# A change to a kernel

A Trainium2 kernel in raw Bass. Each change is traced through the code before it is run; then its result is given, and at the end why.

## The inputs

From the reference program:

~~~python
kernel_name = 'mk_xattn_ffn_d1_seqx_r2_a9c83a'
_drawn_inputs = setup_inputs
def setup_inputs(seed: int=0):
    np.random.seed(seed)
    _w = jnp.asarray
    def _rec_inputs():
        import jax
        import jax.numpy as jnp
        _rk = jax.random.key(seed)
        x = -7.109e-05 + 0.9999 * jax.random.normal(jax.random.fold_in(_rk, 1), (8, 224, 2048), jnp.float32)
        _lenS = 224 - jax.random.randint(jax.random.fold_in(_rk, 7), (8,), 0, max(1, 224 // 4) + 1, jnp.int32)
        _lenS2 = 750 - jax.random.randint(jax.random.fold_in(_rk, 8), (8,), 0, max(1, 750 // 4) + 1, jnp.int32)
        _ctx_4096P = jax.random.normal(jax.random.fold_in(_rk, 11), (8, 16, 2048), jnp.float32)
        _ctx_4096c = jax.random.dirichlet(jax.random.fold_in(_rk, 511), 0.3 * jnp.ones((16,), jnp.float32), (8, 750))
        _ctx_4096t = jnp.einsum('bsk,bkd->bsd', _ctx_4096c, _ctx_4096P)
        _ctx_4096t = _ctx_4096t * jax.lax.rsqrt(jnp.mean(jnp.square(_ctx_4096t)) + 1e-12) * 0.953939
        ctx_4096 = -0.00010331 + 0.999899 * (_ctx_4096t + 0.3 * jax.random.normal(jax.random.fold_in(_rk, 611), (8, 750, 2048), jnp.float32))
        return (x, ctx_4096)
    x, ctx_4096 = _rec_inputs()
    def _L0_xattn_setup():
        import jax, jax.numpy as jnp
        import numpy as np
        key = jax.random.key(seed)
        k1, k2 = jax.random.split(key)
        B, Lq, Lk, D = (16, 512, 1024, 2048)
        query = jax.random.normal(k1, (B, Lq, D), dtype=jnp.float32)
        key_t = jax.random.normal(k2, (B, Lk, D), dtype=jnp.float32)
        return {'query': query, 'key': key_t}
    _L0_xattn_all = _L0_xattn_setup()
    _L0_xattn_in = {k: v for k, v in _L0_xattn_all.items() if k in ()}
    del _L0_xattn_all
    def _L0_ffn_setup():
        import jax, jax.numpy as jnp
        import numpy as np
        TOP_K = 2
        SCALING = 32.0 / 64.0
        key = jax.random.key(seed)
        ks = jax.random.split(key, 6)
        Bsz, S, Din, Dout, R, E = (4, 1024, 2048, 2048, 64, 16)
        x = jax.random.normal(ks[0], (Bsz, S, Din), dtype=jnp.float32)
        base_w = jax.random.normal(ks[1], (Dout, Din), dtype=jnp.float32) * 0.02
        base_b = jax.random.normal(ks[2], (Dout,), dtype=jnp.float32) * 0.02
        A = jax.random.normal(ks[3], (R, Din), dtype=jnp.float32) * (1.0 / np.sqrt(Din))
        B = jax.random.normal(ks[4], (E, Dout, R), dtype=jnp.float32) * 0.02
        router_w = jax.random.normal(ks[5], (E, Din), dtype=jnp.float32) * 0.02
        return {'x': x, 'base_w': base_w, 'base_b': base_b, 'A': A, 'B': B, 'router_w': router_w}
    _L0_ffn_all = _L0_ffn_setup()
    _L0_ffn_in = {k: v for k, v in _L0_ffn_all.items() if k in ('base_w', 'base_b', 'A', 'B', 'router_w')}
    del _L0_ffn_all
    return {'x': x, 'ctx_4096': ctx_4096, 'L0_ffn_base_w': _L0_ffn_in['base_w'], 'L0_ffn_base_b': _L0_ffn_in['base_b'], 'L0_ffn_A': _L0_ffn_in['A'], 'L0_ffn_B': _L0_ffn_in['B'], 'L0_ffn_router_w': _L0_ffn_in['router_w']}
def setup_inputs(seed=0):
    import zlib
    import numpy as np
    out = dict(_drawn_inputs(seed))
    spreads = {}
    factors = {'L0_ffn_base_b': 5.508}
    for name, (base, spread) in spreads.items():
        noise = np.random.default_rng([zlib.crc32(name.encode()), seed]).standard_normal(out[name].shape)
        drawn = base * np.exp(spread * noise) if base else spread * noise
        out[name] = jnp.asarray(drawn.astype(out[name].dtype))
    for name, factor in factors.items():
        out[name] = (out[name] * factor).astype(out[name].dtype)
    return out
~~~

## The kernel

This version passes the check below. Parts that the changes do not touch are left out, as marked.

~~~python
# ... lines 1 to 3 stand in the diff
ALU = mybir.AluOpType
ACT = mybir.ActivationFunctionType
AX = mybir.AxisListType
F32 = mybir.dt.float32
F32R = mybir.dt.float32r
P = 128
BANK = 512
EPS = 1e-5
TOP_EPS = 1e-6
SCALING = 0.5
STATS = 6
def as_f32(ap):
    return ap.bitcast(F32)
def at_least(eng, sem, value):
    if isinstance(value, int) and value <= 0:
        return
    eng.wait_ge(sem, value)
# ... lines 21 to 24 left out
GT_AT = (18, 20)
NEXT_AT = (21, 22)
# ... lines 27 to 30 left out
def build_identity(pool, ident, sem):
    pool.memset(ident[:, :], 0.0).then_inc(sem, 1)
# ... lines 33 to 42 stand in the diff
    NT = -(-LK // P)
    FULL = LK // P
    REST = LK - FULL * P
    CH = D // BANK
    RE = R + E
    G = R * E
# ... lines 49 to 51 left out
    T = NB * LQ
# ... lines 53 to 58 left out
    PK = 4
    NP = K // PK
    BP = KB // PK
# ... lines 62 to 66 left out
    x2_d = nc.dram_tensor("x2_scratch", [T, D], F32).ap()
    xT_d = nc.dram_tensor("xT_scratch", [P, KD, T], F32).ap()
    gT_d = nc.dram_tensor("gT_scratch", [P, KG, T], F32).ap()
    out = out.rearrange("b s d -> (b s) d")
    x_v = x.rearrange("b (q p) d -> b p q d", p=QT)
    x2_v = x2_d.rearrange("(b q p) d -> b p q d", q=NQ, p=QT)
    NX = KD // 4
# ... lines 74 to 92 stand in the diff
        of = {name: [j for j in jobs if j[0] in kinds] for name, jobs in JOBS.items()}
        before = 0
        for name in JOBS:
            if name == stage:
                break
            before += TIMES[name] * len(of[name])
        n = of[stage].index(job)
# ... lines 100 to 102 left out
    def job_no(stage, b, name, n=0):
        return number(stage, b, (name, n), {j[0] for jobs in JOBS.values() for j in jobs})
    def act_no(stage, b, name, n=0):
        return number(stage, b, (name, n), BY_ACT)
    def slot_of(stage, name, n=0):
        return JOBS[stage].index((name, n)) % 2
# ... lines 109 to 114 stand in the diff
        gated = sb("gated", [QT, NQ, G])
        gT_st = sb("gT_st", [P, KG, LQ])
        hT = sb("hT", [RE, LQ])
        hn = sb("hn", [QT, NQ, RE])
        st1 = sb("st1", [QT, NQ, CH, STATS])
        st2 = sb("st2", [QT, NQ, CH, STATS])
        mv1 = sb("mv1", [QT, NQ, 2])
        mv2 = sb("mv2", [QT, NQ, 2])
        ve1 = sb("ve1", [QT, NQ])
        ve2 = sb("ve2", [QT, NQ])
        rs1 = sb("rs1", [QT, NQ])
        rs2 = sb("rs2", [QT, NQ])
        nb1 = sb("nb1", [QT, NQ])
        nb2 = sb("nb2", [QT, NQ])
        mhalf = sb("mhalf", [QT, NQ])
        nmax = sb("nmax", [QT, NQ])
        rsum = sb("rsum", [QT, NQ])
        rinv = sb("rinv", [QT, NQ])
# ... lines 133 to 156 stand in the diff
        a_raw = sb("a_raw", [P, K, P])
        piece = sb("piece", [P, RING, OT, PK * P])
        ax_h[0] = sb("ax_h0", [P, KW, P], F32R)
        ax_l[0] = sb("ax_l0", [P, KW, P], F32R)
        res = sb("res", [P, 2, BANK])
        bias_b = sb("bias_b", [P, BANK])
# ... lines 163 to 173 left out
        work = stack.enter_context(nc.psum_tensor("work", [P, 2, 2 * BANK], F32))
        def place(stage, name, n=0):
# ... lines 176 to 187 left out
        def w_bank(c, k):
            if isinstance(c, int) and c == 0 and k < FIRST_W:
                return work[:, k // 2, (k % 2) * BANK:(k % 2 + 1) * BANK]
            return wT[:, k % WB, :]
# ... lines 192 to 197 stand in the diff
        xres_loaded = sem("xres_loaded")
        filled = sem("filled")
        high_done = sem("high_done")
        drained = sem("drained")
        score_step = sem("score_step")
        scores_done = sem("scores_done")
# ... lines 204 to 207 left out
        val_ready = sem("val_ready")
        val_used = sem("val_used")
# ... lines 210 to 212 left out
        x2_done = sem("x2_done")
        x2_stored = sem("x2_stored")
        stat1, aggr1, var1, rstd1, bias1 = (sem(f"ln1_{n}") for n in ("stats", "aggr", "var", "rstd", "bias"))
        stat2, aggr2, var2, rstd2, bias2 = (sem(f"ln2_{n}") for n in ("stats", "aggr", "var", "rstd", "bias"))
        ln1_done = sem("ln1_done")
        ln2_done = sem("ln2_done")
# ... lines 219 to 235 left out
        bias_loaded = sem("bias_loaded")
        res_ready = sem("res_ready")
# ... lines 238 to 243 stand in the diff
            total = 16 * sum(LOADS[j] for j in mine)
            return c * total + 16 * sum(LOADS[j] for j in mine if j <= p)
        def load_piece(eng, c, p):
            s = p % RING
            if p >= BP:
                cols = slice((p - BP) * PK * P, (p - BP + 1) * PK * P)
                src = W[bass.ds(c * BANK, BANK), cols].rearrange("(o p) i -> p o i", p=P)
                eng.dma_start(piece[:, s, :, :], src).then_inc(piece_loaded[s], 16)
            else:
                for o in range(OT):
                    src = Bw[p * EP:(p + 1) * EP, bass.ds(c * BANK + o * P, P), :].rearrange("e p r -> p e r")
                    dst = piece[:, s, o, :].rearrange("p (e r) -> p e r", e=EP)
                    eng.dma_start(dst, src).then_inc(piece_loaded[s], 16)
# ... lines 257 to 261 left out
        block = stack.enter_context(nc.Block())
        @block.sync
# ... lines 264 to 286 stand in the diff
                        sp.wait_ge(xT_stored, (NB - 2) * 16)
                        sp.wait_ge(gT_stored, (NB - 2) * 16)
# ... lines 289 to 292 left out
                if last:
                    done = (CH - 1) * BANK
                    sp.wait_ge(x2_done, b * (NQ * CH) + NQ * (CH - 1))
                    sp.dma_start(x2_v[b][:, :, 0:done], x2[:, :, 0:done]).then_inc(x2_stored, 16)
                if stage != "first":
                    store_gT(b - 1, drained_gT=job_no(stage, b, "gT", NG - 1) + 1)
                sp.wait_ge(x2_done, (b + 1) * (NQ * CH))
                sp.dma_start(x2_v[b][:, :, done:D], x2[:, :, done:D]).then_inc(x2_stored, 16)
            def store_xT(b):
                sp.wait_ge(xT_staged, (b + 1) * NX)
                sp.dma_start(xT_d[:, :, bass.ds(b * LQ, LQ)], xT_st[:, :, :]).then_inc(xT_stored, 16)
            def store_gT(b, drained_gT):
                sp.wait_ge(drained, drained_gT)
                sp.dma_start(gT_d[:, :, bass.ds(b * LQ, LQ)], gT_st[:, :, :]).then_inc(gT_stored, 16)
# ... lines 307 to 312 left out
            def load_res(c, t, par, half):
                at_least(sp, out_stored[par], half * 16)
                sp.dma_start(res[:, par, :], x2_d[bass.ds(t * P, P), bass.ds(c * BANK, BANK)]).then_inc(
# ... lines 316 to 339 left out
                with sp.Fori(1, TT // 2) as i:
                    pair(c, i)
# ... lines 342 to 353 stand in the diff
            one(NB - 1, "last")
            load_piece(sp, 0, RING - 1)
# ... lines 356 to 366 left out
            store_gT(NB - 1, drained_gT=job_no("tail", NB, "gT", NG - 1) + 1)
# ... lines 368 to 373 left out
            chunk(NC - 1, False)
        @block.tensor
# ... lines 376 to 423 stand in the diff
                if stage != "pre":
                    take(job_no(stage, b, name, n))
                for i in range(4):
                    k = 4 * n + i
                    for q in range(NQ):
                        at = (i // 2) * BANK + (i % 2) * LQ + q * QT
# ... lines 430 to 451 stand in the diff
                    pe.matmul(out, ar_h[:, k, :], nT_h[:, k, :], start=(k == 0), stop=False)
                    pe.matmul(out, ar_h[:, k, :], nT_l[:, k, :], start=False, stop=False)
                    last = pe.matmul(out, ar_l[:, k, :], nT_h[:, k, :], start=False, stop=(k == KD - 1))
                if hi == KD:
                    last.then_inc(filled, 1)
            def x2T_of(stage, b, of, src, groups=range(NX)):
                pe.wait_ge(ln2_done, (of + 1) * NQ)
                for n in groups:
                    transpose_rows(stage, b, "x2T", src, n)
            def hidden_back(stage, b):
                take(job_no(stage, b, "hN"))
                pe.wait_ge(drained, job_no(stage, b, "hid") + 1)
                slot = slot_of(stage, "hN")
# ... lines 465 to 467 left out
                last.then_inc(filled, 1)
            def exps_T(stage, b):
                for q in range(NQ):
                    pe.wait_ge(exp_done, b * NQ + q + 1)
                    take(job_no(stage, b, "eT", q))
                    slot = slot_of(stage, "eT", q)
                    for t in range(NT):
                        at = (t // 3) * BANK + (t % 3) * QT
                        last = pe.transpose(work[:, slot, at:at + QT],
                                            prob[:, q, t * P:(t + 1) * P], ident[0:QT, 0:QT])
                    last.then_inc(filled, 1)
            def outputs_of(stage, b):
# ... lines 480 to 489 stand in the diff
                        if e in GT_AT:
                            pe.wait_ge(gated_done, b * NQ)
                            transpose_rows(stage, b, "gT", gated, GT_AT.index(e))
                    if stage == "last" and e in FIRST_W_AT:
                        for k in range(2):
                            transpose_weights(0, 2 * FIRST_W_AT.index(e) + k)
                    if stage != "last" and e in QT_AT:
                        pe.wait_ge(ln1_done, b * NQ + NQ)
                        transpose_rows(stage, b, "qT", xn, QT_AT.index(e))
                    if t == 0 and c >= 2:
                        pe.wait_ge(x2_done, b * (NQ * CH) + NQ * (c - 1))
                    pe.wait_ge(val_ready, b * (CH * NT) + e + 1)
# ... lines 502 to 508 stand in the diff
                    last.then_inc(val_used, 1)
            def one(b, stage):
                scores_of(b, stage)
                if stage != "first":
                    x2T_of(stage, b, b - 1, x2, (NX - 1,))
# ... lines 514 to 522 left out
            def transpose_weights(c, k):
# ... lines 524 to 526 left out
                if isinstance(c, int) and c == 0 and k < FIRST_W:
                    pe.wait_ge(drained, job_no("last", NB - 1, "gT", k // 2) + 1)
                elif isinstance(c, int) and c == 0 and k < FIRST_W + WB:
                    pe.wait_ge(x2_done, NB * NQ * CH)
# ... lines 531 to 536 left out
            def start_tile(g):
                if isinstance(g, int) and g < 2:
                    pe.wait_ge(x2_done, (NB - 1) * (NQ * CH) + NQ * (CH - 1))
# ... lines 540 to 606 left out
        def _(act):
            def high(stage, b, name, n, out, cols, width):
# ... lines 609 to 624 stand in the diff
                               scale=rstd[:, 0:1]).then_inc(sem_done, 1)
            def normalise(out, tile, q, rstd, bias, sem_done):
                act.activation(out[:, q, :], tile[:, q, :], ACT.Identity, bias=bias[:, q:q + 1],
                               scale=rstd[:, q:q + 1]).then_inc(sem_done, 1)
# ... lines 629 to 635 stand in the diff
                act.activation(prob[:, q, 0:LK], all_scores(q), ACT.Exp, bias=nmax[:, q:q + 1],
                               scale=1.0, accum_out=rsum[:, q:q + 1]).then_inc(exp_done, 1)
            def routing_exp(of):
# ... lines 639 to 656 stand in the diff
                exponentials(b, 1)
                for q in range(NQ):
                    high(stage, b, "eT", q, eT_h[:, q, :, :].rearrange("p (k i) c -> p k (i c)", k=2), 2, 3 * QT)
# ... lines 660 to 662 left out
                for e in range(NR, CH * NT):
# ... lines 664 to 666 left out
                    if stage != "last" and e in LN1_AT:
                        if e == LN1_AT[0]:
                            act.wait_ge(bias1, b + 2)
                        normalise(xn, xn, LN1_AT.index(e), rs1, nb1, ln1_done)
                    if stage != "first" and e == ROUTE_EXP_AT:
                        routing_exp(b - 1)
                    if stage != "last" and e - 3 in QT_AT:
                        n = QT_AT.index(e - 3)
# ... lines 675 to 686 stand in the diff
            def split_g(g, par):
                act.wait_ge(ag_loaded, g * 16 + 16)
                act.activation(ag_h[par][:, :, :], a_raw[:, 0:KB, :], ACT.Copy).then_inc(ag_high, 1)
            def split_x(g, par, parts=range(XP)):
                act.wait_ge(ax_loaded, g * 16 + 16)
                for i in parts:
                    part = slice(4 * i, 4 * i + 4)
                    act.activation(ax_h[par][:, part, :], a_raw[:, KB:K, :][:, part, :],
                                   ACT.Copy).then_inc(ax_high, 1)
# ... lines 696 to 700 left out
            def store(c, t, par):
                act.wait_ge(out_ready, c * TT + t + 1)
                act.dma_start(out[bass.ds(t * P, P), bass.ds(c * BANK, BANK)], res[:, par, :]).then_inc(
# ... lines 704 to 743 left out
            def over_nT():
                act.wait_ge(xT_staged, NB * NX)
# ... lines 746 to 756 left out
            act.wait_ge(val_ready, NB * CH * NT)
            for k in range(FIRST_W):
                weight_high(0, k)
            act.wait_ge(val_used, NB * CH * NT)
# ... lines 761 to 776 left out
        def _(dve):
            def low(stage, b, name, n, high_part, low_part, cols, width):
# ... lines 779 to 797 stand in the diff
            def aggregate(st, mv, sem_aggr):
                for q in range(NQ):
                    dve.bn_aggr(mv[:, q, :], st[:, q, :, :].rearrange("p c s -> p (c s)")).then_inc(sem_aggr, 1)
            def variance(mv, ve, sem_aggr, sem_var, n):
                dve.wait_ge(sem_aggr, n * NQ + NQ)
                dve.tensor_scalar(ve[:, :], mv[:, :, 1], EPS, None, ALU.add).then_inc(sem_var, 1)
            def shift(mv, rs, nb, sem_rstd, sem_bias, n):
# ... lines 805 to 807 left out
            def row_max(b):
                for q in range(NQ):
                    dve.wait_ge(scores_done, b * NQ + q + 1)
                    dve.reduce_max(nmax[:, q:q + 1], all_scores(q), AX.X,
                                   negate=True).then_inc(max_ready, 1)
            def residual(b, c):
# ... lines 814 to 818 left out
                dve.wait_ge(val_used, b * (CH * NT) + (c + 1) * NT)
                for q in range(NQ):
                    cols = slice(c * BANK, (c + 1) * BANK)
                    dve.scalar_tensor_tensor(x2[:, q, cols], scores[0:QT, (c + 1) % 2, q * BANK:(q + 1) * BANK],
                                             rinv[:, q:q + 1], x2[:, q, cols], ALU.mult,
                                             ALU.add).then_inc(x2_done, 1)
            def hidden_out(stage, b):
                dve.wait_ge(filled, job_no(stage, b, "hid") + 1)
                dve.tensor_copy(hT[:, :], hid_place(stage)).then_inc(drained, 1)
            def hidden_back(stage, b):
                dve.wait_ge(filled, job_no(stage, b, "hN") + 1)
                dve.tensor_copy(hn[:, :, :].rearrange("p q r -> p (q r)"),
                                work[0:QT, slot_of(stage, "hN"), 0:NQ * RE]).then_inc(drained, 1)
# ... lines 832 to 863 left out
            def run_route(stage, b, of, lo, hi):
                steps = route_steps(stage, b, of)
                assert len(steps) == ROUTE
                for n in range(lo, hi):
                    if n == 0:
                        dve.wait_ge(drained, job_no(stage, b, "hN") + 1)
                    else:
                        dve.wait_ge(route, of * ROUTE + n)
                    if n == 2:
                        dve.wait_ge(rexp_done, of + 1)
                    steps[n]().then_inc(route, 1)
            def gated_T(stage, b, of, n):
                if n == 0:
                    at_least(dve, gT_stored, of * 16)
                dve.wait_ge(filled, job_no(stage, b, "gT", n) + 1)
                src = work[:, slot_of(stage, "gT", n), :].rearrange("p (k c) -> p k c", k=2)[:, :, 0:2 * LQ]
                dve.tensor_copy(four_blocks(gT_st, n), src).then_inc(drained, 1)
# ... lines 881 to 917 stand in the diff
                for q in range(NQ):
                    three = lambda tile: tile[:, q, :, :].rearrange("p (k i) c -> p k (i c)", k=2)
                    low(stage, b, "eT", q, three(eT_h), three(eT_l), 2, 3 * QT)
                if old:
                    hidden_out(stage, b)
                for e in range(NR, CH * NT):
                    value_low(b, e)
                    c, t = e // NT, e % NT
                    if old and e == HN_AT + 3:
                        hidden_back(stage, b)
                    if old and e in ROUTE_AT:
                        run_route(stage, b, b - 1, *ROUTE_AT[e])
                    if new and e - 3 in QT_AT:
                        n = QT_AT.index(e - 3)
# ... lines 932 to 940 stand in the diff
                        if t == 4:
                            dve.wait_ge(x2_done, b * (NQ * CH) + c * NQ)
                        stats(x2, st2, stat2, (t - 4) * CH + c - 1)
                if not new:
# ... lines 945 to 952 stand in the diff
                dve.tensor_tensor(w_hl[:, k, 1, :], w_bank(c, k), as_f32(w_hl[:, k, 0, :]),
                                  ALU.subtract).then_inc(w_ready, 1)
            def split_low(g, par, parts=range(XP)):
                for i in parts:
                    dve.wait_ge(ax_high, g * XP + i + 1)
                    part = slice(4 * i, 4 * i + 4)
                    dve.tensor_tensor(ax_l[par][:, part, :], a_raw[:, KB:K, :][:, part, :],
                                      as_f32(ax_h[par][:, part, :]), ALU.subtract).then_inc(ax_low, 1)
# ... lines 961 to 964 left out
            def chunk(c, more, hooks):
# ... lines 966 to 985 left out
                finish(g0 + TT - 2, 0)
                if more:
# ... lines 988 to 994 stand in the diff
            for c in range(CH):
                dve.wait_ge(x_first[c], 16)
                for q in range(NQ):
                    stats(xn, st1, stat1, q * CH + c)
            dve.wait_ge(stat1, NQ * CH)
            aggregate(st1, mv1, aggr1)
            variance(mv1, ve1, aggr1, var1, 0)
            shift(mv1, rs1, nb1, rstd1, bias1, 0)
            dve.wait_ge(bias1, 1)
            for i in range(CH):
                cols = slice(i * BANK, (i + 1) * BANK)
                dve.tensor_scalar(xn[:, 0, cols], xn[:, 0, cols], rs1[:, 0:1], nb1[:, 0:1], ALU.mult,
                                  ALU.add).then_inc(ln1_first[0], 1)
            for n in range(NX):
                low("pre", 0, "qT", n, four_blocks(nT_h, n), four_blocks(nT_l, n), 2, 2 * LQ)
            dve.wait_ge(consts_ready, 2 + E)
            one(0, "first")
            with dve.Fori(1, NB - 1) as b:
                one(b, "mid")
            one(NB - 1, "last")
            def last_stats():
                dve.wait_ge(x2_done, NB * NQ * CH)
                for q in range(NQ):
                    stats(x2, st2, stat2, q * CH + CH - 1)
                dve.wait_ge(stat2, NB * NQ * CH)
# ... lines 1020 to 1052 left out
        def _(pool):
# ... lines 1054 to 1056 left out
            def normalise_second(tile, rstd, bias, sem_done):
                for i in range(CH):
                    cols = slice(i * BANK, (i + 1) * BANK)
                    pool.tensor_scalar(tile[:, 1, cols], tile[:, 1, cols], rstd[:, 1:2], bias[:, 1:2], ALU.mult,
                                       ALU.add).then_inc(sem_done, 1)
            def stage_xT(stage, b, of):
                if not (isinstance(of, int) and of == 0):
                    at_least(pool, xT_stored, of * 16)
                for n in range(NX):
                    pool.wait_ge(drained, job_no(stage, b, "x2T", n) + 1)
# ... lines 1067 to 1069 left out
            def gate(of):
                pool.wait_ge(route, of * ROUTE + ROUTE)
# ... lines 1072 to 1076 left out
            def split_low(g, par):
                pool.wait_ge(ag_high, g + 1)
                pool.tensor_tensor(ag_l[par][:, :, :], a_raw[:, 0:KB, :], as_f32(ag_h[par][:, :, :]),
                                   ALU.subtract).then_inc(ag_low, 1)
# ... lines 1081 to 1115 left out
            with pool.Fori(1, TT // 2) as i:
                pair(0, i)
# ... lines 1118 to 1134 stand in the diff
        dt = _mybir.dt.from_np(_np.dtype(dtype))
        args.append(nc.dram_tensor(f"out_{i}_dram", shape, dt, kind="ExternalOutput").ap())
    xattn_ffn_kernel(nc, *args)
# ... lines 1138 to 1140 left out
~~~

## The check

Each version is built for the chip and then run in the instruction-level simulator with its race detector on. The run must end, and the outputs must be finite and agree with the reference within bounds. A version can fail by a data race, a semaphore race, a deadlock, NaN or inf, wrong values, a read of memory that it has not written, or a refusal by the build. The simulator fills memory that was never written with NaN and refuses most reads of bytes that still belong to an earlier tile.

## Change 1, to the kernel above

~~~diff
--- before.py
+++ after.py
@@ -1,3 +1,4 @@
+import math
 from contextlib import ExitStack
 import concourse.bass as bass
 from concourse import mybir
@@ -33,10 +34,10 @@
     pool.wait_ge(sem, 1)
     pool.affine_select(out=ident[:, :], in_=ident[:, :], compare_op=ALU.not_equal, fill=1.0, base=0,
                        pattern=[[-1, P]], channel_multiplier=1).then_inc(sem, 1)
-def xattn_ffn_kernel(nc, x, ctx, W, bias, A, Bw, router, out):
+def xattn_ffn_kernel(nc, x, ctx, W, bias, Bw, ctxT, arT, out):
     NB, LQ, D = x.shape
     LK = ctx.shape[1]
-    R, E = A.shape[0], router.shape[0]
+    E, R = Bw.shape[0], Bw.shape[2]
     QT = LQ // 2
     NQ = 2
     KD = D // P
@@ -74,19 +75,22 @@
     NG = KG // 4
     def group(name, n):
         return [(name, i) for i in range(n)]
-    X2T_AFTER = (KD - 3, KD - 2, KD - 1)
-    BEFORE = [j for k in range(KD) for j in [("ctxT", k)] +
-              ([("x2T", X2T_AFTER.index(k))] if k in X2T_AFTER else [])] + [("x2T", NX - 1)]
+    CP = 2
+    NPC = KD // CP
+    LR = 4
+    HR = 2
+    X2T_BEFORE = (NPC - 3, NPC - 2, NPC - 1)
+    BEFORE = group("x2T", NX)
     HID_EARLY = KD - 7
     OLD = [("hid", 0), ("hN", 0)]
     JOBS = {
         "pre": group("qT", NX),
-        "first": group("ctxT", KD) + group("eT", NQ) + group("qT", NX) + group("arT", 2),
+        "first": group("eT", NQ) + group("qT", NX),
         "mid": BEFORE + group("eT", NQ) + OLD + group("qT", NX) + group("gT", NG),
         "last": BEFORE + group("eT", NQ) + OLD + group("gT", NG),
         "tail": group("x2T", NX) + OLD + group("gT", NG),
     }
-    BY_ACT = ("arT", "qT", "ctxT", "x2T", "eT")
+    BY_ACT = ("qT", "x2T", "eT")
     TIMES = {"pre": 1, "first": 1, "mid": NB - 2, "last": 1, "tail": 1}
     assert all(len(jobs) % 2 == 0 for jobs in JOBS.values())
     def number(stage, b, job, kinds):
@@ -109,6 +113,10 @@
     with ExitStack() as stack:
         def sb(name, shape, dt=F32, of=stack):
             return of.enter_context(nc.sbuf_tensor(name, shape, dt))
+        def sb_in(name, shape, of):
+            low = sb(name + "_l", shape, F32R, of)
+            size = 4 * math.prod(shape[1:])
+            return low, nc.alloc_sbuf_tensor_at(name + "_in", shape, F32, offset=nc.sbuf_base - size)
         def sem(name):
             return stack.enter_context(nc.semaphore(name))
         ident = sb("ident", [P, P])
@@ -133,24 +141,24 @@
         rank = sb("rank", [QT, E])
         t16 = [sb(f"t16_{i}", [QT, NQ, E]) for i in range(10)]
         t1 = [sb(f"t1_{i}", [QT, NQ]) for i in range(9)]
-        CT = 3
         NR = 4
         with ExitStack() as first:
-            ctxT_h = sb("ctxT_h", [P, CT, LK], F32R, first)
-            ctxT_l = sb("ctxT_l", [P, CT, LK], F32R, first)
+            ctxT_l, ctxT_in = sb_in("ctxT", [P, LR, CP, LK], first)
             prob = sb("prob", [QT, NQ, NT * P], F32, first)
             xn = sb("xn", [QT, NQ, D], F32, first)
             val_h = sb("val_h", [P, NR, BANK], F32R, first)
-            val_l = sb("val_l", [P, NR, BANK], F32R, first)
+            ctxT_h = [sb("ctxT_h0", [P, CP, LK], F32R, first), None]
             eT_h = sb("eT_h", [P, NQ, NT, QT], F32R, first)
-            eT_l = sb("eT_l", [P, NQ, NT, QT], F32R, first)
-            raw = sb("raw", [P, NT, D], F32, first)
+            sb("spacer_raw", [P, 400], F32, first)
+            raw, raw_in = sb_in("raw", [P, NT, D], first)
             x2 = sb("x2", [QT, NQ, D], F32, first)
             nT_h = sb("nT_h", [P, KD, LQ], F32R, first)
             nT_l = sb("nT_l", [P, KD, LQ], F32R, first)
             xT_st = sb("xT_st", [P, KD, LQ], F32, first)
             ar_h = sb("ar_h", [P, KD, RE], F32R, first)
-            ar_l = sb("ar_l", [P, KD, RE], F32R, first)
+            ar_l, ar_in = sb_in("ar", [P, KD, RE], first)
+            eT_l = sb("eT_l", [P, NQ, NT, QT], F32R, first)
+            ctxT_h[1] = sb("ctxT_h1", [P, CP, LK], F32R, first)
         ag_h, ag_l, ax_h, ax_l = ([None, None] for _ in range(4))
         ag_h[0] = sb("ag_h0", [P, KB, P], F32R)
         ag_l[0] = sb("ag_l0", [P, KB, P], F32R)
@@ -192,6 +200,11 @@
         ident_ready = sem("ident_ready")
         consts_ready = sem("consts_ready")
         ar_loaded = sem("ar_loaded")
+        ar_high = sem("ar_high")
+        ar_ready = sem("ar_ready")
+        ctx_loaded = [sem(f"ctx_loaded{i}") for i in range(LR)]
+        ctx_high_done = sem("ctx_high_done")
+        ctx_ready = sem("ctx_ready")
         raw_loaded = [sem(f"raw_loaded{c}") for c in range(CH)]
         x_first = [sem(f"x_first{c}") for c in range(CH)]
         xn_loaded = sem("xn_loaded")
@@ -238,6 +251,13 @@
         tile_done = sem("tile_done")
         out_ready = sem("out_ready")
         out_stored = [sem(f"out_stored{i}") for i in range(2)]
+        def score_done(eng, b, j):
+            if j < NPC - 1:
+                eng.wait_ge(score_step, b * (NPC - 1) + j + 1)
+            else:
+                eng.wait_ge(scores_done, b * NQ + NQ)
+        def ring(j):
+            return j % LR
         LOADS = [OT if p < BP else 1 for p in range(NP)]
         def piece_count(c, p):
             mine = [j for j in range(NP) if j % RING == p % RING]
@@ -264,23 +284,32 @@
         def _(sp):
             def load_raw(b, c):
                 cols = slice(c * BANK, (c + 1) * BANK)
-                sp.dma_start(raw[:, 0:FULL, cols],
+                sp.dma_start(raw_in[:, 0:FULL, cols],
                              ctx[b, 0:FULL * P, cols].rearrange("(t p) d -> p t d", p=P)).then_inc(raw_loaded[c], 16)
-                sp.dma_start(raw[0:REST, FULL, cols], ctx[b, FULL * P:LK, cols]).then_inc(raw_loaded[c], 16)
+                sp.dma_start(raw_in[0:REST, FULL, cols], ctx[b, FULL * P:LK, cols]).then_inc(raw_loaded[c], 16)
+            def load_ctxT(b, j):
+                sp.dma_start(ctxT_in[:, j % LR, :, :], ctxT[b, j]).then_inc(ctx_loaded[j % LR], 16)
             def one(b, stage):
                 last = stage == "last"
                 if not last:
                     if stage == "first":
                         sp.wait_ge(filled, job_no("pre", 0, "qT", NX - 1) + 1)
                     else:
-                        sp.wait_ge(filled, job_no("mid", b, "ctxT", 0))
+                        sp.wait_ge(filled, job_no("mid", b, "x2T", 0))
                     sp.dma_start(xn[:, :, :], x_v[b + 1]).then_inc(xn_loaded, 16)
+                for j in range(LR, NPC):
+                    score_done(sp, b, j - LR)
+                    load_ctxT(b, j)
                 if stage != "first":
                     sp.wait_ge(filled, job_no(stage, b, "x2T", NX - 1) + 1)
                 sp.dma_start(x2[:, :, :], x_v[b]).then_inc(xres_loaded, 16)
+                if not last:
+                    for j in range(LR):
+                        score_done(sp, b, NPC - LR + j)
+                        load_ctxT(b + 1, j)
                 for c in range(CH):
                     if not last:
-                        sp.wait_ge(val_ready, b * (CH * NT) + (c + 1) * NT)
+                        sp.wait_ge(val_used, b * (CH * NT) + (c + 1) * NT)
                         load_raw(b + 1, c)
                     if last and c == 0:
                         sp.wait_ge(filled, job_no(stage, b, "eT", NQ - 1) + 1)
@@ -342,12 +371,12 @@
             for c in range(CH):
                 cols = slice(c * BANK, (c + 1) * BANK)
                 sp.dma_start(xn[:, :, cols], x_v[0][:, :, cols]).then_inc(x_first[c], 16)
+            for j in range(LR):
+                load_ctxT(0, j)
             sp.wait_ge(consts_ready, 1)
             for c in range(CH):
                 load_raw(0, c)
-            an = gated[0:RE, :, :].rearrange("p q g -> p (q g)")
-            sp.dma_start(an[0:R, :], A).then_inc(ar_loaded, 16)
-            sp.dma_start(an[R:RE, :], router).then_inc(ar_loaded, 16)
+            sp.dma_start(ar_in[:, :, :], arT).then_inc(ar_loaded, 16)
             one(0, "first")
             with sp.Fori(1, NB - 1) as b:
                 one(b, "mid")
@@ -376,48 +405,33 @@
         def _(pe):
             def take(no):
                 at_least(pe, drained, no - 1)
-            def transpose_block(stage, b, k):
-                if k % (KD // CH) == 0:
-                    pe.wait_ge(raw_loaded[k // (KD // CH)], b * 32 + 32)
-                if stage == "first" and k < 2:
-                    pe.wait_ge(drained, k + 1)
-                else:
-                    take(job_no(stage, b, "ctxT", k))
-                slot = slot_of(stage, "ctxT", k)
-                for t in range(NT):
-                    rows = P if t < FULL else REST
-                    last = pe.transpose(work[:, slot, t * P:t * P + rows],
-                                        raw[0:rows, t, k * P:(k + 1) * P], ident[0:rows, 0:rows])
-                last.then_inc(filled, 1)
             def scores_of(b, stage):
-                job = lambda k: job_no(stage, b, "ctxT", k)
                 def products(k, q):
                     for lo, hi in ((0, CUT), (CUT, LK)):
                         out = all_scores(q)[:, lo:hi]
                         qh = nT_h[:, k, q * QT:(q + 1) * QT]
                         ql = nT_l[:, k, q * QT:(q + 1) * QT]
-                        ch = ctxT_h[:, k % CT, lo:hi]
-                        cl = ctxT_l[:, k % CT, lo:hi]
+                        ch = ctxT_h[(k // CP) % HR][:, k % CP, lo:hi]
+                        cl = ctxT_l[:, (k // CP) % LR, k % CP, lo:hi]
                         pe.matmul(out, qh, ch, start=(k == 0), stop=False)
                         pe.matmul(out, qh, cl, start=False, stop=False)
                         last = pe.matmul(out, ql, ch, start=False, stop=(k == KD - 1))
                     return last
-                if stage == "first":
-                    transpose_block(stage, b, 0)
-                    transpose_block(stage, b, 1)
-                for k in range(KD - 2):
-                    transpose_block(stage, b, k + 2)
-                    if stage != "first" and k + 2 in X2T_AFTER:
-                        x2T_of(stage, b, b - 1, x2, (X2T_AFTER.index(k + 2),))
-                    pe.wait_ge(drained, job(k) + 1)
-                    for q in reversed(range(NQ)):
-                        if stage != "first" and k == 0:
-                            pe.wait_ge(x2_done, b * (NQ * CH) - q * NQ)
-                        last = products(k, q)
+                for j in range(NPC - 1):
+                    if stage != "first" and j in X2T_BEFORE:
+                        x2T_of(stage, b, b - 1, x2, (X2T_BEFORE.index(j),))
+                    pe.wait_ge(ctx_ready, b * NPC + j + 1)
+                    for k in range(CP * j, CP * j + CP):
+                        for q in reversed(range(NQ)):
+                            if stage != "first" and k == 0:
+                                pe.wait_ge(x2_done, b * (NQ * CH) - q * NQ)
+                            last = products(k, q)
                     last.then_inc(score_step, 1)
-                for q in range(NQ):
-                    for k in (KD - 2, KD - 1):
-                        pe.wait_ge(drained, job(k) + 1)
+                if stage != "first":
+                    x2T_of(stage, b, b - 1, x2, (X2T_BEFORE.index(NPC - 1),))
+                pe.wait_ge(ctx_ready, b * NPC + NPC)
+                for q in range(NQ):
+                    for k in range(KD - CP, KD):
                         last = products(k, q)
                     last.then_inc(scores_done, 1)
             def transpose_rows(stage, b, name, src, n):
@@ -430,22 +444,14 @@
                         last = pe.transpose(place(stage, name, n)[:, at:at + QT],
                                             src[:, q, k * P:(k + 1) * P], ident[0:QT, 0:QT])
                 last.then_inc(filled, 1)
-            def transpose_ar(n):
-                pe.wait_ge(ar_loaded, 32)
-                take(job_no("first", 0, "arT", n))
-                an = gated[0:RE, :, :].rearrange("p q g -> p (q g)")
-                for i in range(8):
-                    k = 8 * n + i
-                    at = (i // 4) * BANK + (i % 4) * RE
-                    last = pe.transpose(work[:, slot_of("first", "arT", n), at:at + RE],
-                                        an[:, k * P:(k + 1) * P], ident[0:RE, 0:RE])
-                last.then_inc(filled, 1)
             def hidden_of(stage, b, lo=0, hi=KD):
                 if stage == "tail":
                     take(job_no(stage, b, "hid"))
                 else:
                     pe.wait_ge(exp_done, b * NQ + 1)
                 out = hid_place(stage)
+                if lo == 0:
+                    pe.wait_ge(ar_ready, 1)
                 for k in range(lo, hi):
                     if k % 4 == 0:
                         pe.wait_ge(drained, job_no(stage, b, "x2T", k // 4) + 1)
@@ -480,10 +486,6 @@
                 pe.wait_ge(drained, job_no(stage, b, "eT", NQ - 1) + 1)
                 for e in range(CH * NT):
                     c, t = e // NT, e % NT
-                    if stage != "last" and e in NEXT_AT:
-                        transpose_block("mid", b + 1, NEXT_AT.index(e))
-                    if stage == "first" and e in GT_AT:
-                        transpose_ar(GT_AT.index(e))
                     if stage != "first":
                         if e == HN_AT:
                             hidden_back(stage, b)
@@ -502,7 +504,7 @@
                     for q in range(NQ):
                         out = scores[0:QT, (c + 1) % 2, q * BANK:(q + 1) * BANK]
                         eh, el = eT_h[:, q, t, :], eT_l[:, q, t, :]
-                        vh, vl = val_h[:, e % NR, :], val_l[:, e % NR, :]
+                        vh, vl = val_h[:, e % NR, :], raw[:, t, c * BANK:(c + 1) * BANK]
                         pe.matmul(out, eh, vh, start=(t == 0), stop=False)
                         pe.matmul(out, eh, vl, start=False, stop=False)
                         last = pe.matmul(out, el, vh, start=False, stop=(t == NT - 1))
@@ -609,16 +611,14 @@
                 act.wait_ge(filled, job_no(stage, b, name, n) + 1)
                 src = place(stage, name, n).rearrange("p (k c) -> p k c", k=cols)[:, :, 0:width]
                 act.activation(out, src, ACT.Copy).then_inc(high_done, 1)
-            def ctx_high(stage, b, k):
-                if k >= CT:
-                    act.wait_ge(score_step, b * (KD - 2) + k - CT + 1)
-                act.wait_ge(filled, job_no(stage, b, "ctxT", k) + 1)
-                act.activation(ctxT_h[:, k % CT, :], work[:, slot_of(stage, "ctxT", k), 0:LK],
-                               ACT.Copy).then_inc(high_done, 1)
+            def ctx_high(b, j):
+                if j >= HR:
+                    score_done(act, b, j - HR)
+                act.wait_ge(ctx_loaded[j % LR], (b * (NPC // LR) + j // LR + 1) * 16)
+                act.activation(ctxT_h[j % HR][:, :, :], ctxT_in[:, j % LR, :, :],
+                               ACT.Copy).then_inc(ctx_high_done, 1)
             def four_blocks(tile, n):
                 return tile[:, 4 * n:4 * n + 4, :].rearrange("p (k i) c -> p k (i c)", k=2)
-            def eight_blocks(tile, n):
-                return tile[:, 8 * n:8 * n + 8, :].rearrange("p (k i) c -> p k (i c)", k=2)
             def quarter(tile, i, rstd, bias, sem_done):
                 cols = slice(i * BANK, (i + 1) * BANK)
                 act.activation(tile[:, 0, cols], tile[:, 0, cols], ACT.Identity, bias=bias[:, 0:1],
@@ -629,7 +629,9 @@
             def value_high(b, e):
                 at_least(act, val_used, b * (CH * NT) + e - NR + 1)
                 c, t = e // NT, e % NT
-                act.activation(val_h[:, e % NR, :], raw[:, t, c * BANK:(c + 1) * BANK],
+                if t == 0:
+                    act.wait_ge(raw_loaded[c], b * 32 + 32)
+                act.activation(val_h[:, e % NR, :], raw_in[:, t, c * BANK:(c + 1) * BANK],
                                ACT.Copy).then_inc(val_high, 1)
             def exponentials(b, q):
                 act.wait_ge(max_ready, b * NQ + q + 1)
@@ -639,18 +641,23 @@
                 act.wait_ge(route, of * ROUTE + 2)
                 act.activation(t16[1][:, :, :], t16[0][:, :, :], ACT.Exp).then_inc(rexp_done, 1)
             def one(b, stage):
-                for k in range(0 if stage == "first" else 2, KD):
-                    ctx_high(stage, b, k)
-                    if stage != "first" and k in (7, 9):
-                        if k == 7:
+                for j in range(0 if stage == "first" else HR, NPC):
+                    ctx_high(b, j)
+                    if stage != "first" and j in (3, 4):
+                        if j == 3:
                             act.wait_ge(bias2, b)
                             act.wait_ge(x2_stored, b * 16)
-                        normalise(x2, x2, (k - 7) // 2, rs2, nb2, ln2_done)
-                    if stage != "first" and k in X2T_AFTER:
-                        n = X2T_AFTER.index(k)
+                        normalise(x2, x2, j - 3, rs2, nb2, ln2_done)
+                    if stage == "first" and j == 3:
+                        act.wait_ge(ar_loaded, 16)
+                        act.activation(ar_h[:, :, :], ar_in[:, :, :], ACT.Copy).then_inc(ar_high, 1)
+                    if stage != "first" and j >= NPC - 2:
+                        n = j - (NPC - 2)
                         high(stage, b, "x2T", n, four_blocks(nT_h, n), 2, 2 * LQ)
-                    if k in (5, 8, 10, 11):
-                        value_high(b, (5, 8, 10, 11).index(k))
+                    if j in (2, 4, 5, 6):
+                        value_high(b, (2, 4, 5, 6).index(j))
+                if stage != "first":
+                    high(stage, b, "x2T", 2, four_blocks(nT_h, 2), 2, 2 * LQ)
                 exponentials(b, 0)
                 if stage != "first":
                     high(stage, b, "x2T", NX - 1, four_blocks(nT_h, NX - 1), 2, 2 * LQ)
@@ -675,12 +682,11 @@
                         if stage == "mid" and n == 0:
                             act.wait_ge(xT_staged, b * NX)
                         high(stage, b, "qT", n, four_blocks(nT_h, n), 2, 2 * LQ)
-                    if stage == "first" and e - 3 in GT_AT:
-                        n = GT_AT.index(e - 3)
-                        high(stage, b, "arT", n, eight_blocks(ar_h, n), 2, 4 * RE)
                 if stage != "last":
-                    for k in range(2):
-                        ctx_high("mid", b + 1, k)
+                    for j in range(HR):
+                        if j == 0:
+                            act.wait_ge(scores_done, b * NQ + NQ)
+                        ctx_high(b + 1, j)
             def weight_high(c, k):
                 act.wait_ge(w_filled, c * K + k + 1)
                 act.activation(w_hl[:, k, 0, :], w_bank(c, k), ACT.Copy).then_inc(w_high, 1)
@@ -779,19 +785,17 @@
                 dve.wait_ge(high_done, act_no(stage, b, name, n) + 1)
                 src = place(stage, name, n).rearrange("p (k c) -> p k c", k=cols)[:, :, 0:width]
                 dve.tensor_tensor(low_part, src, as_f32(high_part), ALU.subtract).then_inc(drained, 1)
-            def ctx_low(stage, b, k):
-                dve.wait_ge(high_done, act_no(stage, b, "ctxT", k) + 1)
-                dve.tensor_tensor(ctxT_l[:, k % CT, :], work[:, slot_of(stage, "ctxT", k), 0:LK],
-                                  as_f32(ctxT_h[:, k % CT, :]), ALU.subtract).then_inc(drained, 1)
+            def ctx_low(b, j):
+                dve.wait_ge(ctx_high_done, b * NPC + j + 1)
+                dve.tensor_tensor(ctxT_l[:, j % LR, :, :], ctxT_in[:, j % LR, :, :],
+                                  as_f32(ctxT_h[j % HR][:, :, :]), ALU.subtract).then_inc(ctx_ready, 1)
             def four_blocks(tile, n):
                 return tile[:, 4 * n:4 * n + 4, :].rearrange("p (k i) c -> p k (i c)", k=2)
-            def eight_blocks(tile, n):
-                return tile[:, 8 * n:8 * n + 8, :].rearrange("p (k i) c -> p k (i c)", k=2)
             def value_low(b, e):
                 c, t = e // NT, e % NT
                 dve.wait_ge(val_high, b * (CH * NT) + e + 1)
-                dve.tensor_tensor(val_l[:, e % NR, :], raw[:, t, c * BANK:(c + 1) * BANK],
-                                  as_f32(val_h[:, e % NR, :]), ALU.subtract).then_inc(val_ready, 1)
+                cols = slice(c * BANK, (c + 1) * BANK)
+                dve.tensor_tensor(raw[:, t, cols], raw_in[:, t, cols], as_f32(val_h[:, e % NR, :]), ALU.subtract).then_inc(val_ready, 1)
             def stats(tile, st, sem_stat, i):
                 q, c = i // CH, i % CH
                 dve.bn_stats(st[:, q, c, :], tile[:, q, c * BANK:(c + 1) * BANK]).then_inc(sem_stat, 1)
@@ -881,37 +885,43 @@
             def one(b, stage):
                 old, new = stage != "first", stage != "last"
                 x2T_low = lambda n: low(stage, b, "x2T", n, four_blocks(nT_h, n), four_blocks(nT_l, n), 2, 2 * LQ)
-                for k in range(KD):
-                    if k >= 2 or stage == "first":
-                        ctx_low(stage, b, k)
-                    if old and k < 4:
-                        if k == 0:
+                for j in range(NPC):
+                    if j >= HR or stage == "first":
+                        ctx_low(b, j)
+                    if old and j < 2:
+                        if j == 0:
                             dve.wait_ge(x2_done, b * (NQ * CH))
-                        stats(x2, st2, stat2, 2 * k)
-                        stats(x2, st2, stat2, 2 * k + 1)
-                        if k == 3:
+                        for i in range(4 * j, 4 * j + 4):
+                            stats(x2, st2, stat2, i)
+                        if j == 1:
                             dve.wait_ge(stat2, b * (NQ * CH))
-                    if old and k == 4:
-                        aggregate(st2, mv2, aggr2)
-                        variance(mv2, ve2, aggr2, var2, b - 1)
-                    if old and k == 5:
+                            aggregate(st2, mv2, aggr2)
+                            variance(mv2, ve2, aggr2, var2, b - 1)
+                    if old and j == 2:
                         shift(mv2, rs2, nb2, rstd2, bias2, b - 1)
-                    if new and 6 <= k < 10:
-                        if k == 6:
+                    if stage == "first" and j == 3:
+                        dve.wait_ge(ar_high, 1)
+                        dve.tensor_tensor(ar_l[:, :, :], ar_in[:, :, :], as_f32(ar_h[:, :, :]),
+                                          ALU.subtract).then_inc(ar_ready, 1)
+                    if new and j in (3, 4):
+                        if j == 3:
                             dve.wait_ge(xn_loaded, b * 16 + 16)
-                        stats(xn, st1, stat1, 2 * (k - 6))
-                        stats(xn, st1, stat1, 2 * (k - 6) + 1)
-                        if k == 9:
+                        for i in range(4 * (j - 3), 4 * (j - 3) + 4):
+                            stats(xn, st1, stat1, i)
+                        if j == 4:
                             dve.wait_ge(stat1, b * (NQ * CH) + 2 * NQ * CH)
-                    if new and k == 10:
+                    if new and j == 5:
                         aggregate(st1, mv1, aggr1)
                         variance(mv1, ve1, aggr1, var1, b + 1)
-                    if new and k == 11:
+                    if new and j == 6:
                         shift(mv1, rs1, nb1, rstd1, bias1, b + 1)
-                    if old and k in X2T_AFTER:
-                        x2T_low(X2T_AFTER.index(k))
-                    if k in (11, 12, 13, 14):
-                        value_low(b, k - 11)
+                    if old and j >= NPC - 2:
+                        x2T_low(j - (NPC - 2))
+                    if j >= NPC - 2:
+                        value_low(b, 2 * (j - (NPC - 2)))
+                        value_low(b, 2 * (j - (NPC - 2)) + 1)
+                if old:
+                    x2T_low(2)
                 row_max(b)
                 if old:
                     x2T_low(NX - 1)
@@ -932,9 +942,6 @@
                         low(stage, b, "qT", n, four_blocks(nT_h, n), four_blocks(nT_l, n), 2, 2 * LQ)
                     if old and e - 3 in GT_AT:
                         gated_T(stage, b, b - 1, GT_AT.index(e - 3))
-                    if stage == "first" and e - 3 in GT_AT:
-                        n = GT_AT.index(e - 3)
-                        low(stage, b, "arT", n, eight_blocks(ar_h, n), eight_blocks(ar_l, n), 2, 4 * RE)
                     if c >= 1 and t == 3:
                         residual(b, c - 1)
                     if not new and c >= 1 and t in (4, 5):
@@ -945,8 +952,8 @@
                     for k in range(FIRST_W):
                         weight_low(0, k)
                 else:
-                    for k in range(2):
-                        ctx_low("mid", b + 1, k)
+                    for j in range(HR):
+                        ctx_low(b + 1, j)
                 residual(b, CH - 1)
             def weight_low(c, k):
                 dve.wait_ge(w_high, c * K + k + 1)
@@ -988,7 +995,7 @@
                     split_low(g0 + TT, 0)
                     weight_low(c + 1, 0)
                     weight_low(c + 1, 1)
-            dve.memset(raw[96:P, FULL, :], 0.0).then_inc(consts_ready, 1)
+            dve.memset(raw_in[96:P, FULL, :], 0.0).then_inc(consts_ready, 1)
             dve.memset(prob[:, :, LK:NT * P], 0.0).then_inc(consts_ready, 1)
             for e in range(E):
                 dve.memset(rank[:, e:e + 1], float(E - e)).then_inc(consts_ready, 1)
@@ -1118,17 +1125,23 @@
             with pool.Fori(1, NC) as c:
                 with pool.Fori(0, TT // 2) as i:
                     pair(c, i)
-_INS = ["x", "ctx_4096", "L0_ffn_base_w", "L0_ffn_base_b", "L0_ffn_A", "L0_ffn_B", "L0_ffn_router_w"]
+_INS = ["x", "ctx_4096", "L0_ffn_base_w", "L0_ffn_base_b", "L0_ffn_B"]
 _OUTS = [((8, 224, 2048), "float32")]
 def kernel(**inputs):
     import numpy as _np
     import concourse.bacc as _bacc
     from concourse import mybir as _mybir
     from concourse.bass_utils import run_bass_kernel_spmd as _run
-    nc = _bacc.Bacc("TRN2", target_bir_lowering=False, num_devices=1)
+    nc = _bacc.Bacc("TRN2", target_bir_lowering=False, num_devices=1, dynamic_dma_scratch_size=8192)
+    laid = {name: _np.asarray(inputs[name]) for name in _INS}
+    ctx = laid["ctx_4096"]
+    nb, lk, d = ctx.shape
+    laid["ctxT"] = ctx.transpose(0, 2, 1).reshape(nb, d // 256, 2, 128, lk).transpose(0, 1, 3, 2, 4)
+    ar = _np.concatenate([_np.asarray(inputs["L0_ffn_A"]), _np.asarray(inputs["L0_ffn_router_w"])], axis=0)
+    laid["arT"] = ar.T.reshape(d // 128, 128, ar.shape[0]).transpose(1, 0, 2)
     arrays, args = {}, []
-    for name in _INS:
-        a = _np.ascontiguousarray(inputs[name])
+    for name, a in laid.items():
+        a = _np.ascontiguousarray(a)
         arrays[f"in_{name}_dram"] = a
         args.append(nc.dram_tensor(f"in_{name}_dram", a.shape, _mybir.dt.from_np(a.dtype), kind="ExternalInput").ap())
     for i, (shape, dtype) in enumerate(_OUTS):
~~~

### Trace

1. Hunks in order.
   - Imports: `math` is added.
   - Signature: A and router go; `ctxT`, `arT` come; `E, R` are read from `Bw`.
   - Constants and JOBS: CP=2, NPC=8, LR=4, HR=2; the ctxT and arT jobs are dropped.
   - `sb_in`: an F32R tensor and an F32 alias of the same bytes.
   - SBUF list: ctxT ring, `raw`/`raw_in`, `ar_l`/`ar_in`, a spacer, two `ctxT_h`.
   - Semaphores: ar_high, ar_ready, ctx_loaded[4], ctx_high_done, ctx_ready.
   - SP: `load_ctxT`; `load_raw` now waits on val_used; arT is loaded in one DMA.
   - PE: no context or ar transposes; scores run per pair; `vl` is read from `raw`.
   - ACT and DVE: `ctx_high`/`ctx_low` per pair; x2T, stats and value work are rescheduled; the ar split is added.
   - Host: layouts for ctxT and arT, scratch size 8192.

2. Host layouts. ctx becomes (8,2048,750), then (8,8,2,128,750), then (8,8,128,2,750). Element d = 256j+128c+p, so k = 2j+c, which matches `(k // CP)` and `k % CP`. arT is (128,16,80), with A rows before router rows as before. Argument order x, ctx, W, bias, B, ctxT, arT, out equals the new signature. Bw is (16,2048,64), so E=16 and R=64.

3. Space in bytes per partition. The old sum shows that 32-byte padding is plausible: old `raw` began at 2·9024+6144+16384+8192+8192+5376+5376 = 67712 within the phase. New: 24000+6144+16384+8192+6016+5376+1600 = 67712, the same. From there raw to 116864, x2 133248, nT_h 147584, nT_l 161920, xT_st 176256, ar_h 181376, ar_l 186496, eT_l 191872, ctxT_h1 197888. The permanent tensors before it: 512+8192+7168+896+640+384+64+192+128+64+1280+288 = 19808. Total 217696. Of 229376, less 8192 of scratch, about 221,000 remain, so it fits by about 3,300. With the usual 16 KiB carveout it would not fit, so the `dynamic_dma_scratch_size=8192` argument is what carries it.

4. Do the aliases coincide? Sizes are 24000, 49152 and 5120, all multiples of 32, so `nc.sbuf_base - size` is the start of the low tensor whether or not the base is rounded. The Trainium skill does not say how this allocator call behaves.

5. Context ring. ctx_loaded[s] gets two DMAs per batch. `ctx_high` waits `(b * 2 + j // 4 + 1) * 16`: for b=0, j=0 it is 16; j=4 it is 32; for b=1, j=3 it is 48. Loads of j=4..7 wait for score j-4, next-batch loads wait for score 4+j, and j=3 takes `scores_done` b*2+2. score_step gets 7 increments a batch, which matches `b * (NPC - 1) + j + 1`. Each slot's ACT and DVE reads precede ctx_ready and thus PE's score. Ordered.

6. `ctxT_h` has two slots; `ctx_high` for j≥2 waits for score j-2. For the next batch, j=0 waits for scores_done b*2+2, which covers pairs 6 and 7. Closed by that line.

7. Raw in place. `value_high` waits raw_loaded at t=0 (e=0, 6, 12, 18); `value_low` waits val_high and writes `raw` over the bytes read; PE waits val_ready. Refill waits val_used `b * (CH * NT) + (c + 1) * NT`, so PE's reads of that column block are finished. Pad rows 110..127 of t=5 are zeroed by the memset, and 0-0 keeps them zero in every batch. Finite and ordered.

8. Does the weight phase now overwrite `raw` while PE reads it? ACT's `act.wait_ge(val_ready, NB * CH * NT)` precedes `weight_high(0, k)` for k<FIRST_W, and val_used comes only afterwards. Before the change PE no longer read raw at that point; now it does. ACT itself already passed `value_high` for e=23, which waits val_used b*24+20, so e=18 and 19 (t=0,1 of c=3) are used. If `w_hl` follows `bias_b` and RING is 3, it begins at 4096+4096+12288+24576+8192+8192+4096+2048 = 67584. Four k at 4096 each end at 83968; raw t=1 ends at 67712+16384 = 84096. Only t=0 and 1 are touched, so this closes on that layout. The declaration of `w_hl`, RING and FIRST_W are left out, so it is not fully visible.

9. Early pieces and `a_raw` in the last batch lie at 8192 to 45056, over ctxT, prob and xn. Loads there come after `filled` of the last eT, hence after the scores and prob transposes. The first ax tiles (`ax_h0`, `ax_l0`) and `res` lie over the end of xn, val_h, ctxT_h0 and eT_h. ACT's wait on val_used for all 192 steps is printed; the loads of `res` and bias are partly left out.

10. The removed blocks held the wait `drained, job(k) + 1`, which also covered nT from qT. What orders PE's first products after `low("pre", ...)`? Only ctx_ready ≥ 1, raised by a DVE instruction after those lows. The Trainium skill states that VectorE's queue is strict FIFO and that the next DVE op does not issue until the pipe empties, though it warns the drain is no visibility fence for an unsynchronised reader. Here a completion increment of a later instruction stands between, and the warning concerns a following op without a semaphore. From the first batch to b=1, qT 2 and 3 rest on the same thing, with x2_done also behind them. In later batches `take` of gT 1 already covers all qT. This is the softest place.

11. nT overwrite by x2T. `high` n=0 (blocks 0..3) runs at j=6 after score step 4; n=1 (blocks 4..7) after step 5; n=2 (blocks 8..11) after step 5; n=3 waits `filled` of x2T 3, which PE raises after all scores. Closed.

12. Deadlock in mid. PE before j=5 needs ln2_done: ACT at j=3 and 4, waiting on bias2 from DVE j=2. PE before j=6 needs the drains of earlier jobs only. x2T 2 needs x2T 0 drained: DVE j=6, after ACT j=6, whose `ctx_high(6)` needs score step 4. ctx_low(7) precedes x2T_low(1), so pair 7 is never held. Value lows 0..3 at j=6 and 7 need value highs from j=2,4,5,6. No cycle.

13. Job counts: pre 4, first 6, mid 14, last 10, tail 8, all even. ACT's kinds are issued x2T, eT, qT, as counted. stat1 reaches 16 at b=0, as waited; stat2 reaches 8b. SP's xn load waits for all jobs before x2T 0, which includes the qT transposes.

14. ar: loaded 16, ACT copy, ar_high, DVE subtract in place, ar_ready; `hidden_of` waits for it at lo=0. Two-input DVE ops all start at partition 0, so operands are legal.

15. Weighing: no certain fault appears. The riskiest new access is PE's read of `raw` against the first weight writes, closed by value_high's val_used wait together with the preserved 67712 offset; after it comes the nT ordering through ctx_ready. The forecast is a pass, with a data race as the likeliest alternative.

Verdict before the run: it passes the check (chance of passing: 71 in 100).

### Result

The version read memory that it had not written, or went out of bounds.

~~~text
RuntimeError: Attempt to read data for sbuf tensor raw_in_50 (id: 54) accessed memory that's potentially conflicting with
  - raw_l (line 115, 
~~~

## Trying a fix

The message, cut after `raw_l (line 115, `, refuses a read through `raw_in_50` (id 54) of bytes last written as `raw_l`; line 115 is the `return` of `sb`. Batch 0 owns all of `raw_in`: a memset fills partitions 96 to 127 and DMAs fill 0 to 109. At t = 5, the new `value_low` writes `raw[:, t, cols]` on all 128 partitions. The refill rewrites only `raw_in[0:REST, FULL, cols]`, partitions 0 to 109, so 110 to 127 stay with `raw_l`, and batch 1's `value_high` reads them. Whole `ctxT` slots are refilled and `ar` is split once, so neither has this slip. A repair must keep pad rows out of both aliases' use. Limiting ACT, DVE and PE to 110 rows at t = 5 needs no new write or wait; the dropped products had zero weights.

~~~diff
--- before.py
+++ after.py
@@ -504,6 +504,7 @@
                     for q in range(NQ):
                         out = scores[0:QT, (c + 1) % 2, q * BANK:(q + 1) * BANK]
-                        eh, el = eT_h[:, q, t, :], eT_l[:, q, t, :]
-                        vh, vl = val_h[:, e % NR, :], raw[:, t, c * BANK:(c + 1) * BANK]
+                        rows = P if t < FULL else REST
+                        eh, el = eT_h[0:rows, q, t, :], eT_l[0:rows, q, t, :]
+                        vh, vl = val_h[0:rows, e % NR, :], raw[0:rows, t, c * BANK:(c + 1) * BANK]
                         pe.matmul(out, eh, vh, start=(t == 0), stop=False)
                         pe.matmul(out, eh, vl, start=False, stop=False)
@@ -632,5 +633,6 @@
                 if t == 0:
                     act.wait_ge(raw_loaded[c], b * 32 + 32)
-                act.activation(val_h[:, e % NR, :], raw_in[:, t, c * BANK:(c + 1) * BANK],
+                rows = P if t < FULL else REST
+                act.activation(val_h[0:rows, e % NR, :], raw_in[0:rows, t, c * BANK:(c + 1) * BANK],
                                ACT.Copy).then_inc(val_high, 1)
             def exponentials(b, q):
@@ -796,5 +798,7 @@
                 dve.wait_ge(val_high, b * (CH * NT) + e + 1)
                 cols = slice(c * BANK, (c + 1) * BANK)
-                dve.tensor_tensor(raw[:, t, cols], raw_in[:, t, cols], as_f32(val_h[:, e % NR, :]), ALU.subtract).then_inc(val_ready, 1)
+                rows = P if t < FULL else REST
+                dve.tensor_tensor(raw[0:rows, t, cols], raw_in[0:rows, t, cols],
+                                  as_f32(val_h[0:rows, e % NR, :]), ALU.subtract).then_inc(val_ready, 1)
             def stats(tile, st, sem_stat, i):
                 q, c = i // CH, i % CH
~~~

Every row read through `raw_in` at t = 5 is now one that the DMA has just refilled, and PE reads only rows that `value_low` wrote. The sums keep all 750 context rows; no semaphore count or byte of space changes. The new risk is a float32r product over 110 partitions. The larger one is a fault hidden until now in the last batch or the weight phase, where overlaid buffers rest partly on left-out lines. A pass is more likely than not. Chance of passing: 76 in 100.

The patched version passed the check.

The pass, in the simulator and not on a chip, confirms the cure: at t = 5 no batch now touches the stale pad rows. It gives nothing up. "A repair must keep pad rows out of both aliases' use" is false: rewriting them through `raw_in` before each read would also do. By the printed lines, the `raw_in[96:P, FULL, :]` memset, its SP wait and one `consts_ready` count look unneeded.

## Why change 1 failed

The deciding rule comes from the check: most reads of bytes that still belong to another tile are refused, whatever value they hold. In the kernel before change 1 the low halves went to `val_l`, and no printed line of its batch loop rewrote the pad of `raw`. On a chip the pad would hold 0 − 0 = 0 in the same bytes, and the `prob` pad is zero too, so by the code only the checker objects (not run).

The trace in hindsight. Step 7 is right about the value and the order but stopped too early. It reached the deciding bytes, "Pad rows 110..127 of t=5 are zeroed by the memset, and 0-0 keeps them zero in every batch. Finite and ordered.", and closed on their value. It never asked under which name they were last written when batch 1 reads them. Step 4 asked only whether the alias coincides in address, not what the checker makes of two names on one range.

Step 10's "softest place" and step 15's "riskiest new access" both pointed away from the pad, and step 15's forecast of a pass was wrong. The byte sums of step 3, the ring counts of step 5, the wait arithmetic of step 8 and the job counts of step 13 hold on recount. The patched version leaves those lines alone and passes, so the check found no further fault behind the stop.

To carry over. When a buffer gains a second name for an in-place rewrite inside a loop, compare the partitions of the reload, the rewrite and the next read in the second trip. A pad cleared once under one name, rewritten under the other and then read again under the first fails this check for most reads (here ACT's copy), even if its value stays right.
